# A change to a kernel

A Trainium2 kernel in Tile for eight cores. Each change is traced through the code before it is run; then its result is given, and at the end why.

## The inputs

From the reference program:

~~~python
kernel_name = 'mk_seq_postln_d1_jaxref_r8_254fb9'
_drawn_inputs = setup_float32
def setup_float32(seed: int=0):
    np.random.seed(seed)
    _w = jnp.asarray
    def _L0_attn_setup():
        import jax, jax.numpy as jnp
        import numpy as np
        NUM_HEADS = 16
        HIDDEN = 128
        HEAD = HIDDEN // NUM_HEADS
        key = jax.random.key(0)
        k1, k2 = jax.random.split(key)
        embeddings = jax.random.normal(k1, (4, 256, HIDDEN), dtype=jnp.float32)
        w_qkv = jax.random.normal(k2, (HIDDEN, 3 * HIDDEN), dtype=jnp.float32) * (1.0 / np.sqrt(HIDDEN))
        return {'embeddings': embeddings, 'w_qkv': w_qkv}
    _L0_attn_in = _L0_attn_setup()
    def _L0_ffn_setup():
        import jax, jax.numpy as jnp
        import numpy as np
        B, S, D = (2, 64, 128)
        E, K, I = (16, 8, 128)
        I_SH = 128
        ROUTE_SCALE = 2.826
        key = jax.random.key(0)
        ks = jax.random.split(key, 8)
        s = 0.02
        return {'x': jax.random.normal(ks[0], (B, S, D), dtype=jnp.float32), 'gate_w': jax.random.normal(ks[1], (E, D), dtype=jnp.float32) * s, 'expert_bias': jnp.zeros((E,), dtype=jnp.float32), 'w_gate': jax.random.normal(ks[2], (E, I, D), dtype=jnp.float32) * s, 'w_up': jax.random.normal(ks[3], (E, I, D), dtype=jnp.float32) * s, 'w_down': jax.random.normal(ks[4], (E, D, I), dtype=jnp.float32) * s, 'shared_gate_w': jax.random.normal(ks[5], (I_SH, D), dtype=jnp.float32) * s, 'shared_up_w': jax.random.normal(ks[6], (I_SH, D), dtype=jnp.float32) * s, 'shared_down_w': jax.random.normal(ks[7], (D, I_SH), dtype=jnp.float32) * s}
    _L0_ffn_in = _L0_ffn_setup()
    _d = {'L0_attn_embeddings': _L0_attn_in['embeddings'], 'L0_attn_w_qkv': _L0_attn_in['w_qkv'], 'L0_ffn_gate_w': _L0_ffn_in['gate_w'], 'L0_ffn_expert_bias': _L0_ffn_in['expert_bias'], 'L0_ffn_w_gate': _L0_ffn_in['w_gate'], 'L0_ffn_w_up': _L0_ffn_in['w_up'], 'L0_ffn_w_down': _L0_ffn_in['w_down'], 'L0_ffn_shared_gate_w': _L0_ffn_in['shared_gate_w'], 'L0_ffn_shared_up_w': _L0_ffn_in['shared_up_w'], 'L0_ffn_shared_down_w': _L0_ffn_in['shared_down_w']}
    _x0 = _d['L0_attn_embeddings']
    _d['L0_attn_embeddings'] = jax.random.normal(jax.random.fold_in(jax.random.key(0), 1), (8, 512, 128), dtype=_x0.dtype)
    del _x0
    return _d
def setup_float32(seed=0):
    import zlib
    import numpy as np
    out = dict(_drawn_inputs(seed))
    spreads = {'L0_ffn_expert_bias': (0.0, 0.8)}
    factors = {'L0_ffn_gate_w': 8.0,
     'L0_ffn_w_gate': 8.0,
     'L0_ffn_w_up': 8.0,
     'L0_ffn_w_down': 8.0,
     'L0_ffn_shared_gate_w': 8.0,
     'L0_ffn_shared_up_w': 8.0,
     'L0_ffn_shared_down_w': 8.0}
    for name, (base, spread) in spreads.items():
        noise = np.random.default_rng([zlib.crc32(name.encode()), seed]).standard_normal(out[name].shape)
        drawn = base * np.exp(spread * noise) if base else spread * noise
        out[name] = jnp.asarray(drawn.astype(out[name].dtype))
    for name, factor in factors.items():
        out[name] = (out[name] * factor).astype(out[name].dtype)
    return out
def setup_inputs():
    return {k: jnp.asarray(v).astype(jnp.bfloat16) for k, v in setup_float32(0).items()}
~~~

## The kernel

This version passes the check below.

~~~python
from contextlib import ExitStack
import numpy as np
import concourse.bass as bass
import concourse.tile as tile
from concourse import mybir
BF = mybir.dt.bfloat16
F32 = mybir.dt.float32
ALU = mybir.AluOpType
ACTF = mybir.ActivationFunctionType
D = 128
NB = 4
H = 16
HD = 8
E = 16
NT = 32
SCALE = 1.0 / float(np.sqrt(128.0))
ROUTE_SCALE = 2.826
EPS = 1e-5
LIM = 10.0
SENDS = ((0, 1), (2,), (3,))
UP_PLAN = (
    ((13, 0, 4), (15, 4, 2), (16, 6, 2), (17, 8, 2), (18, 10, 2), (19, 12, 2), (20, 14, 2)),
    ((21, 0, 4), (23, 4, 2), (24, 6, 2), (25, 8, 4), (26, 12, 4)),
    ((28, 0, 4), (29, 4, 4), (30, 8, 4), (31, 12, 4)),
)
EVAC_PLAN = ((13, 17, 18, 20), (21, 25, 26, 27), (28, 29, 30, 31))
def input_shard_spec():
    return {"L0_attn_embeddings": (("core_a", "core_b", "hbm"), None, None)}
def kernel(tc, ins, outs):
    nc = tc.nc
    x_in = ins["L0_attn_embeddings"]
    out = outs[0]
    with (
        tc.sbuf_pool(name="const", bufs=1) as cp,
        tc.sbuf_pool(name="work", bufs=2) as wp,
        tc.sbuf_pool(name="pexp", bufs=4) as pp,
        tc.psum_pool(name="psS", bufs=2) as psS,
        tc.psum_pool(name="psC", bufs=1) as psC,
        tc.psum_pool(name="psM", bufs=3) as psM,
        tc.tile_pool(name="dram", bufs=1, space=bass.MemoryType.DRAM) as dp,
        ExitStack() as order,
    ):
        order.enter_context(tc.manual_schedule())
        xT = cp.tile([128, 512], BF, name="xT")
        nc.sync.dma_start_transpose(out=xT[:], in_=x_in[0, :, :])
        wqkv = cp.tile([128, 3 * D], BF, name="wqkv")
        nc.scalar.dma_start(out=wqkv[:], in_=ins["L0_attn_w_qkv"][:, :])
        mask_np = np.zeros((128, 2 * H), np.float32)
        for p in range(128):
            mask_np[p, p // HD] = LIM
            mask_np[p, H + p // HD] = -LIM
        mask_t = nc.inline_tensor(mask_np, name="hmask")
        mask = cp.tile([128, 2 * H], F32, name="mask")
        nc.scalar.dma_start(out=mask[:], in_=mask_t[:, :])
        nc.scalar.preload_act_table_set("exp_and_others")
        x_tok = cp.tile([128, NB, D], BF, name="x_tok")
        gw = cp.tile([16, D], BF, name="gw")
        ebias16 = cp.tile([128, E], BF, name="ebias16")
        wT = {nm: cp.tile([128, E + 1, 128], BF, name="wT" + nm) for nm in "ugd"}
        for nm, key, skey in (
            ("u", "L0_ffn_w_up", "L0_ffn_shared_up_w"),
            ("g", "L0_ffn_w_gate", "L0_ffn_shared_gate_w"),
            ("d", "L0_ffn_w_down", "L0_ffn_shared_down_w"),
        ):
            nc.sync.dma_start_transpose(
                out=wT[nm][:, 0:E, :].rearrange("p e i -> p (e i)"),
                in_=ins[key][:, :, :].rearrange("e i d -> (e i) d"),
            )
            nc.sync.dma_start_transpose(out=wT[nm][:, E, :], in_=ins[skey][:, :])
            if nm == "u":
                nc.sync.dma_start(out=x_tok[:, 0:2, :], in_=x_in[0, 0:256, :].rearrange("(p b) d -> p b d", b=2))
                nc.sync.dma_start(out=x_tok[:, 2:4, :], in_=x_in[0, 256:512, :].rearrange("(b p) d -> p b d", p=128))
                nc.sync.dma_start(out=gw[:], in_=ins["L0_ffn_gate_w"][:, :])
                nc.sync.dma_start(out=ebias16[:], in_=ins["L0_ffn_expert_bias"][:].partition_broadcast(128))
        zt = cp.tile([128, 128], BF, name="zt")
        nc.vector.memset(zt[:], 0.0)
        idf = cp.tile([128, 128], F32, name="idf")
        idb = cp.tile([128, 128], BF, name="idb")
        mhalf = cp.tile([128, 1], F32, name="mhalf")
        nc.gpsimd.memset(idf[:], 1.0)
        nc.gpsimd.affine_select(
            out=idf[:], in_=idf[:], pattern=[[-1, 128]], compare_op=ALU.is_equal,
            fill=0.0, base=0, channel_multiplier=1,
        )
        nc.vector.tensor_copy(out=idb[:], in_=idf[:])
        nc.vector.memset(mhalf[:], -0.5)
        vaug = cp.tile([128, NB, H, HD + 1], BF, name="vaug")
        nc.vector.memset(vaug[:], 1.0)
        warm = psM.tile([128, 128], F32, tag="m", name="warm")
        def warmup(n):
            for i in range(n):
                nc.tensor.matmul(warm[:], lhsT=zt[:], rhs=zt[:], start=True, stop=True)
        warmup(24)
        xT01 = xT[:, 0:256].rearrange("p (t b) -> p b t", b=2)
        q_ps = psM.tile([128, 128], F32, tag="m", name="q_ps")
        nc.tensor.matmul(q_ps[:], lhsT=wqkv[:, 0:D], rhs=xT01[:, 0, :], start=True, stop=True)
        k_ps = psS.tile([128, 512], F32, tag="S", name="k_ps")
        nc.tensor.matmul(k_ps[:], lhsT=wqkv[:, D:2 * D], rhs=xT[:], start=True, stop=True)
        k2_ps = psS.tile([128, 512], F32, tag="S", name="k2_ps")
        nc.tensor.matmul(k2_ps[:], lhsT=wqkv[:, D:2 * D], rhs=xT[:], start=True, stop=True)
        q2_ps = psM.tile([128, 384], F32, tag="m", name="q2_ps")
        nc.tensor.matmul(q2_ps[:, 0:128], lhsT=wqkv[:, 0:D], rhs=xT01[:, 1, :], start=True, stop=True)
        nc.tensor.matmul(q2_ps[:, 128:384], lhsT=wqkv[:, 0:D], rhs=xT[:, 256:512], start=True, stop=True)
        warmup(5)
        v_ps = psM.tile([128, NB, D], F32, tag="m", name="v_ps")
        def emit_v():
            for b in range(NB):
                nc.tensor.matmul(
                    v_ps[:, b, :], lhsT=xT[:, b * 128:(b + 1) * 128], rhs=wqkv[:, 2 * D:3 * D], start=True, stop=True
                )
        kT = cp.tile([128, 512], BF, name="kT")
        qT = cp.tile([128, 512], BF, name="qT")
        kTm = [cp.tile([128, 512], BF, name=f"kTm{h}") for h in range(H)]
        def clip(dst, src):
            nc.vector.tensor_scalar(dst, src, LIM, -LIM, ALU.min, ALU.max)
        def kmask(h, src=None, eng=None):
            (eng or nc.vector).tensor_scalar(
                kTm[h][:], (kT if src is None else src)[:], mask[:, h:h + 1], mask[:, H + h:H + h + 1], ALU.min, ALU.max
            )
        clip(qT[:, 0:128], q_ps[:])
        kmask(0, k_ps)
        nc.scalar.activation(kT[:], k2_ps[:], ACTF.Copy)
        kmask(1)
        gwT = cp.tile([128, 16], F32, name="gwT")
        ebias = cp.tile([128, E], F32, name="ebias")
        x1 = [cp.tile([128, D], F32, name=f"x1_{b}") for b in range(NB)]
        x1T = cp.tile([128, 512], BF, name="x1T")
        uc = [cp.tile([128, E, 128], BF, name=f"uc{b}") for b in range(3)]
        us = {b: cp.tile([128, E, 128], BF, name=f"us{b}") for b in range(3)}
        cb = [cp.tile([128, E, 128], BF, name=f"cb{b}") for b in range(2)]
        widths = [len(g) * D + (2 if 0 in g else 0) for g in SENDS]
        mine = [cp.tile([128, w], BF, name=f"mine{k}") for k, w in enumerate(widths)]
        every = [cp.tile([128, 8, w], BF, name=f"every{k}") for k, w in enumerate(widths)]
        amax = cp.tile([128, 2], F32, name="amax")
        ones = cp.tile([128, 1], BF, name="ones")
        nc.gpsimd.memset(ones[:], 1.0)
        cdram = dp.tile([2, E, 128], BF, name="cdram")
        S_tiles, P_tiles, ctxs = {}, {}, {}
        def emit_S(n, gap=0):
            b, t = divmod(n, 8)
            S = psS.tile([128, 2, NB, 128], F32, tag="S", name="S")
            S_tiles[n] = S
            for ii in range(2):
                for kb in range(NB):
                    nc.tensor.matmul(
                        S[:, ii, kb, :], lhsT=kTm[2 * t + ii][:, kb * 128:(kb + 1) * 128],
                        rhs=qT[:, b * 128:(b + 1) * 128], start=True, stop=True,
                    )
                if ii == 0 and gap < 0:
                    emit_v()
        def emit_exp(n):
            P = pp.tile([128, 2, NB, 128], BF, tag="P", name="P")
            P_tiles[n] = P
            if n == 0:
                for ii in range(2):
                    nc.scalar.activation(P[:, ii, :, :], S_tiles[n][:, ii, :, :], ACTF.Exp, scale=SCALE)
            else:
                nc.scalar.activation(P[:], S_tiles[n][:], ACTF.Exp, scale=SCALE)
        def emit_ctx(n):
            b, t = divmod(n, 8)
            if t == 0:
                ctxs[b] = psC.tile([128, H, HD + 1], F32, tag="c", name="ctx")
            P = P_tiles.pop(n)
            for ii in range(2):
                for kb in range(NB):
                    nc.tensor.matmul(
                        ctxs[b][:, 2 * t + ii, :], lhsT=P[:, ii, kb, :], rhs=vaug[:, kb, 2 * t + ii, :],
                        start=(t == 0 and ii == 0 and kb == 0),
                        stop=(t == 7 and ii == 1 and kb == NB - 1),
                        skip_group_check=True,
                    )
        st_ = {}
        def rstd_of(mv):
            ve = wp.tile([128, 1], F32, tag="ve", name="ve")
            nc.gpsimd.tensor_scalar(ve[:], mv[:, 1:2], EPS, None, ALU.add)
            r = wp.tile([128, 1], F32, tag="r", name="rstd")
            nc.gpsimd.tensor_tensor(r[:], ve[:], mhalf[:], ALU.pow)
            return r
        between = {}
        def ln1_ops(b):
            ctx = ctxs[b]
            rec = wp.tile([128, H], F32, tag="rec", name="rec")
            at = wp.tile([128, H, HD], F32, tag="at", name="at")
            y = wp.tile([128, D], F32, tag="y", name="y")
            st = wp.tile([128, 6], F32, tag="st", name="st")
            mv = wp.tile([128, 2], F32, tag="mv", name="mv")
            yield nc.vector.reciprocal(rec[:], ctx[:, :, HD])
            yield nc.vector.tensor_tensor(
                at[:], ctx[:, :, 0:HD], rec[:].unsqueeze(2).broadcast_to([128, H, HD]), ALU.mult
            )
            for f in between.pop(b, ()):
                f()
            yield nc.vector.tensor_tensor(y[:], at[:].rearrange("p h d -> p (h d)"), x_tok[:, b, :], ALU.add)
            yield nc.vector.bn_stats(st[:], y[:])
            yield nc.vector.bn_aggr(mv[:], st[:])
            st_[b] = dict(y=y, mv=mv, r=rstd_of(mv))
        def ln1_a(b):
            for _ in ln1_ops(b):
                pass
        def alternate(*chains):
            live = list(chains)
            while live:
                for c in list(live):
                    if next(c, live) is live:
                        live.remove(c)
        def ln1_b(b):
            s = st_[b]
            nc.vector.tensor_scalar(x1[b][:], s["y"][:], s["mv"][:, 0:1], s["r"][:], ALU.subtract, ALU.mult)
        def ln1_c(b, warm=0):
            xp = psM.tile([128, 128], F32, tag="m", name="xp")
            for i in range(warm):
                nc.tensor.matmul(xp[:], lhsT=zt[:], rhs=zt[:], start=True, stop=True)
            nc.tensor.transpose(xp[:], x1[b][:], idf[:])
            x1Tf = wp.tile([128, 128], F32, tag="x1Tf", name="x1Tf")
            nc.vector.tensor_copy(out=x1T[:, b * 128:(b + 1) * 128], in_=xp[:])
            nc.vector.tensor_copy(out=x1Tf[:], in_=xp[:])
            st_[b]["x1Tf"] = x1Tf
        def gate_a(b):
            gp = psM.tile([128, E], F32, tag="m", name="gp")
            nc.tensor.matmul(gp[:], lhsT=st_[b]["x1Tf"][:], rhs=gwT[:], start=True, stop=True)
            st_[b]["gp"] = gp
        def gate_b(b, silu, part=None):
            if part != 1:
                gp = st_[b]["gp"]
                ex = wp.tile([128, E], F32, tag="ex", name="ex")
                e1 = wp.tile([128, E], F32, tag="e1", name="e1")
                if not silu:
                    gm = wp.tile([128, E], F32, tag="gm", name="gm")
                    nc.vector.tensor_scalar(gm[:], gp[:], -80.0, None, ALU.max)
                    st_[b]["gm"] = gm
                else:
                    nc.vector.tensor_scalar_add(e1[:], gp[:], 1e-12)
                    nc.scalar.activation(ex[:], e1[:], ACTF.Silu)
                st_[b]["ex"], st_[b]["e1"] = ex, e1
                if part == 0:
                    return
            for _ in gate_ops(b, silu):
                pass
        def gate_exp(b):
            nc.scalar.activation(st_[b]["ex"][:], st_[b]["gm"][:], ACTF.Exp, scale=-1.0)
        def gate_ops(b, silu, g=None):
            g = g or st_[b]
            ex, e1 = g["ex"], g["e1"]
            s = wp.tile([128, E], F32, tag="s", name="s")
            sel = wp.tile([128, E], F32, tag="sel", name="sel")
            m8 = wp.tile([128, 8], F32, tag="m8", name="m8")
            rep = wp.tile([128, E], F32, tag="rep", name="rep")
            w = wp.tile([128, E], F32, tag="w", name="w")
            sw = wp.tile([128, 1], F32, tag="sw", name="sw")
            rs = wp.tile([128, 1], F32, tag="rs", name="rs")
            c = wp.tile([128, E], BF, tag="c", name="c")
            if not silu:
                yield nc.vector.tensor_scalar_add(e1[:], ex[:], 1.0)
                yield nc.vector.reciprocal(s[:], e1[:])
            else:
                rg = wp.tile([128, E], F32, tag="rg", name="rg")
                yield nc.vector.reciprocal(rg[:], e1[:])
                yield nc.vector.tensor_tensor(s[:], ex[:], rg[:], ALU.mult)
            yield nc.vector.tensor_tensor(sel[:], s[:], ebias[:], ALU.add)
            yield nc.vector.max(m8[:], sel[:])
            yield nc.vector.match_replace(rep[:], m8[:], sel[:], -3.0e38)
            yield nc.vector.scalar_tensor_tensor(w[:], rep[:], -2.9e38, s[:], ALU.is_lt, ALU.mult, accum_out=sw[:])
            yield nc.vector.reciprocal(rs[:], sw[:])
            yield nc.vector.tensor_scalar(c[:], w[:], rs[:], ROUTE_SCALE, ALU.mult, ALU.mult)
            g["c"] = c
        def gate_dma(b):
            ct = psM.tile([16, 128], BF, tag="m", name="ct")
            nc.tensor.transpose(ct[:], st_[b]["c"][:], idb[:])
            cT = wp.tile([16, 128], BF, tag="cT", name="cT")
            nc.vector.tensor_copy(out=cT[:], in_=ct[:])
            nc.sync.dma_start(out=cdram[b, :, :], in_=cT[:])
            nc.sync.dma_start(
                out=cb[b][:], in_=cdram[b, :, :].rearrange("e t -> (e t)").partition_broadcast(128)
            )
        def gate_pe(b, half):
            cbp = psM.tile([128, 8, 128], BF, tag="m", name="cbp")
            c = st_[b]["c"]
            for i in range(8):
                e = 8 * half + i
                nc.tensor.transpose(cbp[:, i, :], c[:, e:e + 1].broadcast_to([128, 128]), idb[:])
            return cbp
        def up_mm(b, e0, n, pool, tag):
            ps = pool.tile([128, n, 128], F32, tag=tag, name="u_ps")
            for i in range(n):
                nc.tensor.matmul(
                    ps[:, i, :], lhsT=wT["u"][:, e0 + i, :], rhs=x1T[:, b * 128:(b + 1) * 128], start=True, stop=True
                )
            return ps
        up_cur = {}
        def up_mms(b, e0, n):
            if e0 % 4 == 0:
                up_cur[b, e0 // 4] = psM.tile([128, 4, 128], F32, tag="m", name="u_ps")
            ps = up_cur[b, e0 // 4]
            for i in range(n):
                nc.tensor.matmul(
                    ps[:, e0 % 4 + i, :], lhsT=wT["u"][:, e0 + i, :], rhs=x1T[:, b * 128:(b + 1) * 128],
                    start=True, stop=True,
                )
        def up_evac(b, k):
            nc.vector.tensor_copy(out=us[b][:, 4 * k:4 * k + 4, :], in_=up_cur[b, k][:])
        def ucmul(b, half, eng):
            r = slice(8 * half, 8 * half + 8)
            eng.tensor_tensor(uc[b][:, r, :], us[b][:, r, :], cb[b][:, r, :], ALU.mult)
        def gwt():
            gw_ps = psM.tile([128, 16], BF, tag="m", name="gw_ps")
            nc.tensor.transpose(gw_ps[:], gw[:], idb[0:16, 0:16])
            nc.vector.tensor_copy(out=gwT[:], in_=gw_ps[:])
            nc.vector.tensor_copy(out=ebias[:], in_=ebias16[:])
        mid = {n: [] for n in range(NT)}
        post = {n: [] for n in range(NT)}
        def qk_range():
            nc.vector.tensor_reduce(amax[:, 0:1], qT[:], mybir.AxisListType.X, ALU.max, apply_absolute_value=True)
            nc.vector.tensor_reduce(amax[:, 1:2], kT[:], mybir.AxisListType.X, ALU.max, apply_absolute_value=True)
            worst = cp.tile([128, 1], F32, name="worst")
            nc.vector.tensor_tensor(worst[:], amax[:, 0:1], amax[:, 1:2], ALU.max)
            w0 = len(SENDS[0]) * D
            nc.vector.tensor_scalar(mine[0][:, w0:w0 + 2], worst[:].broadcast_to([128, 2]), LIM, None, ALU.is_lt)
        post[0].append(lambda: clip(qT[:, 128:512], q2_ps[:]))
        post[6].append(gwt)
        post[7].append(qk_range)
        for b in range(3):
            n0, late = 8 * (b + 1), int(b < 2)
            post[n0].append(lambda b=b: ln1_a(b))
            post[n0 + 2].append(lambda b=b: ln1_b(b))
            (mid[n0 + 4] if late else post[n0 + 3]).append(lambda b=b: ln1_c(b))
            mid[n0 + 4 + late].append(lambda b=b: gate_a(b))
            post[n0 + 4 + late].append(lambda b=b: gate_b(b, False, part=0))
            post[n0 + 5 + late].append(lambda b=b: gate_exp(b))
            if b < 2:
                post[n0 + 5 + late].append(lambda b=b: [None for _ in gate_ops(b, False)])
        for b, plan in enumerate(UP_PLAN):
            for n, e0, ne in plan:
                post[n].insert(0, lambda b=b, e0=e0, ne=ne: up_mms(b, e0, ne))
        for b, plan in enumerate(EVAC_PLAN):
            for k, n in enumerate(plan):
                post[n].append(lambda b=b, k=k: up_evac(b, k))
        post[22].append(lambda: ucmul(0, 0, nc.gpsimd))
        post[25].append(lambda: ucmul(0, 1, nc.gpsimd))
        post[29].append(lambda: ucmul(1, 1, nc.gpsimd))
        for b in range(2):
            between[b + 1] = [lambda b=b: gate_dma(b)]
        g2_ops = []
        def gate2_start():
            g2_ops.append(gate_ops(2, False))
            for _ in range(4):
                next(g2_ops[0])
        post[30].append(gate2_start)
        FF = [(b, e0) for b in range(NB) for e0 in (0, 8)]
        g_t, sg_t, h_t, y_t = {}, {}, {}, {}
        def emit_g(m):
            b, e0 = FF[m]
            g = psS.tile([128, 8, 128], F32, tag="S", name="g")
            for i in range(8):
                nc.tensor.matmul(g[:, i, :], lhsT=wT["g"][:, e0 + i, :], rhs=x1T[:, b * 128:(b + 1) * 128], start=True, stop=True)
            g_t[m] = g
        def emit_silu(m):
            sg = wp.tile([128, 8, 128], BF, tag="sg8", name="sg", bufs=4)
            nc.scalar.activation(sg[:], g_t[m][:], ACTF.Silu)
            sg_t[m] = sg
        def emit_h(m, eng):
            b, e0 = FF[m]
            h = wp.tile([128, 8, 128], BF, tag="h8", name="h", bufs=4)
            eng.tensor_tensor(h[:], sg_t[m][:], uc[b][:, e0:e0 + 8, :], ALU.mult)
            h_t[m] = h
        def emit_res(b):
            nc.tensor.matmul(y_t[b], lhsT=idf[:], rhs=x1[b][:], start=(b == 0), stop=False, skip_group_check=True)
        def emit_d(m):
            b, e0 = FF[m]
            for i in range(8):
                nc.tensor.matmul(
                    y_t[b], lhsT=h_t[m][:, i, :], rhs=wT["d"][:, e0 + i, :], start=False, stop=(m == 7 and i == 7),
                    skip_group_check=True,
                )
        hs = cp.tile([128, 512], BF, name="hs")
        def emit_ds(b):
            nc.tensor.matmul(
                y_t[b], lhsT=hs[:, b * 128:(b + 1) * 128], rhs=wT["d"][:, E, :], start=False, stop=False,
                skip_group_check=True,
            )
        def shared_mm(nm):
            ps = psM.tile([128, 512], F32, tag="m", name="s_ps")
            nc.tensor.matmul(ps[:], lhsT=wT[nm][:, E, :], rhs=x1T[:], start=True, stop=True)
            return ps
        def ln2(b):
            z = y_t[b]
            st = wp.tile([128, 6], F32, tag="st", name="st2")
            nc.vector.bn_stats(st[:], z[:])
            mv = wp.tile([128, 2], F32, tag="mv", name="mv2")
            nc.vector.bn_aggr(mv[:], st[:])
            r = rstd_of(mv)
            st_[b] = dict(mv=mv, r=r)
            if b < 3:
                nmr = wp.tile([128, 1], F32, tag="nmr", name="nmr")
                nc.gpsimd.tensor_scalar(nmr[:], mv[:, 0:1], r[:], -1.0, ALU.mult, ALU.mult)
                st_[b]["nmr"] = nmr
        def ln2_b(b):
            k = [i for i, g in enumerate(SENDS) if b in g][0]
            j = SENDS[k].index(b)
            dst = mine[k][:, j * D:(j + 1) * D]
            if b < 3:
                nc.scalar.activation(dst, y_t[b][:], ACTF.Identity, bias=st_[b]["nmr"][:], scale=st_[b]["r"][:])
            else:
                nc.vector.tensor_scalar(dst, y_t[b][:], st_[b]["mv"][:, 0:1], st_[b]["r"][:], ALU.subtract, ALU.mult)
        emit_S(0, gap=-1)
        for n in range(NT):
            emit_exp(n)
            if n == 0:
                for h in range(2, 6):
                    kmask(h)
                nc.vector.tensor_copy(
                    out=vaug[:, :, :, 0:HD], in_=v_ps[:].rearrange("p b (h d) -> p b h d", h=H)
                )
                for h in range(6, H):
                    kmask(h)
            if n + 1 < NT:
                emit_S(n + 1)
            else:
                emit_g(0)
            for f in mid[n]:
                f()
            if n >= 1:
                emit_ctx(n - 1)
            for f in post[n]:
                f()
        sgs = cp.tile([128, 512], BF, name="sgs")
        def cmul2(half, p):
            r = slice(8 * half, 8 * half + 8)
            nc.vector.tensor_tensor(uc[2][:, r, :], us[2][:, r, :], p[:], ALU.mult)
        sharing = ExitStack()
        def open_share(dst):
            return sharing.enter_context(
                tc.collective(
                    replica_groups=[list(range(8))], shared_outs=[e[:] for e in dst], sems=len(SENDS)
                )
            )
        def send(cc, dst, k):
            inc = cc.remote_dma_broadcast_einops(
                dst[k][:], mine[k][:], remote_sem=cc.sems[k], repeat="R p f -> S p R f"
            )
            cc.wait_inc(cc.sems[k], inc, acquire=[dst[k][:]])
        def store(src, k, engs):
            g = SENDS[k]
            n = 8 // len(engs)
            for i, eng in enumerate(engs):
                rs = slice(n * i, n * i + n)
                if k == 0:
                    dst = out[rs, 0:256, :].rearrange("r (p b) d -> p r (b d)", b=2)
                else:
                    dst = out[rs, 128 * g[0]:128 * g[0] + 128, :].rearrange("r p d -> p r d")
                eng.dma_start(out=dst, in_=src[k][:, rs, 0:len(g) * D])
        emit_ctx(NT - 1)
        emit_g(1)
        alternate(ln1_ops(3), g2_ops[0])
        emit_silu(0)
        emit_silu(1)
        xp = psM.tile([128, 128], F32, tag="m", name="xp")
        Y = psC.tile([128, NB, D], F32, tag="c", name="Y")
        for b in range(NB):
            y_t[b] = Y[:, b, :]
        for b in range(3):
            emit_res(b)
        for i in range(6):
            nc.tensor.matmul(xp[:], lhsT=zt[:], rhs=zt[:], start=True, stop=True)
        c2 = [gate_pe(2, 0), gate_pe(2, 1)]
        ucmul(1, 0, nc.vector)
        ln1_b(3)
        cmul2(0, c2[0])
        emit_g(2)
        emit_silu(2)
        emit_h(0, nc.gpsimd)
        nc.tensor.transpose(xp[:], x1[3][:], idf[:])
        x1Tf = wp.tile([128, 128], F32, tag="x1Tf", name="x1Tf")
        nc.vector.tensor_copy(out=x1T[:, 384:512], in_=xp[:])
        nc.vector.tensor_copy(out=x1Tf[:], in_=xp[:])
        st_[3]["x1Tf"] = x1Tf
        emit_g(3)
        emit_silu(3)
        gate_a(3)
        cmul2(1, c2[1])
        gate_b(3, True, part=0)
        emit_h(1, nc.vector)
        g3 = gate_ops(3, True)
        next(g3)
        emit_g(4)
        emit_silu(4)
        emit_h(2, nc.gpsimd)
        emit_g(5)
        gs, uss = shared_mm("g"), shared_mm("u")
        emit_res(3)
        emit_h(3, nc.vector)
        next(g3)
        next(g3)
        emit_silu(5)
        nc.scalar.activation(sgs[:], gs[:], ACTF.Silu)
        emit_d(1)
        emit_g(6)
        emit_h(4, nc.vector)
        next(g3)
        next(g3)
        emit_silu(6)
        emit_d(0)
        emit_g(7)
        emit_h(5, nc.vector)
        next(g3)
        next(g3)
        emit_silu(7)
        u3 = [up_mm(3, 0, 8, psS, "S")]
        nc.vector.tensor_tensor(hs[:], sgs[:], uss[:], ALU.mult)
        for _ in g3:
            pass
        c3 = [gate_pe(3, 0)]
        emit_ds(0)
        emit_ds(1)
        emit_d(3)
        emit_d(2)
        c3.append(gate_pe(3, 1))
        ln2(0)
        hp = [wp.tile([128, 8, 128], BF, tag="hp", name="hp") for k in range(2)]
        u3.append(up_mm(3, 8, 8, psS, "S"))
        u3hi = wp.tile([128, 8, 128], BF, tag="u3hi", name="u3hi")
        nc.scalar.activation(u3hi[:], u3[1][:], ACTF.Copy)
        nc.vector.tensor_tensor(hp[0][:], sg_t[6][:], u3[0][:], ALU.mult)
        ln2_b(0)
        ln2(1)
        ln2_b(1)
        cc = open_share(every)
        send(cc, every, 0)
        def h3(k):
            h = wp.tile([128, 8, 128], BF, tag="h8", name="h", bufs=4)
            nc.vector.tensor_tensor(h[:], hp[k][:], c3[k][:], ALU.mult)
            h_t[6 + k] = h
        h3(0)
        emit_ds(2)
        emit_ds(3)
        emit_d(4)
        emit_d(5)
        nc.vector.tensor_tensor(hp[1][:], sg_t[7][:], u3hi[:], ALU.mult)
        h3(1)
        ln2(2)
        ln2_b(2)
        emit_d(6)
        emit_d(7)
        send(cc, every, 1)
        ln2(3)
        ln2_b(3)
        send(cc, every, 2)
        sharing.close()
        store(every, 0, (nc.sync,))
        store(every, 1, (nc.sync,))
        store(every, 2, (nc.sync, nc.scalar))
        fl_ps = psM.tile([1, 8], F32, tag="m", name="fl_ps")
        nc.tensor.matmul(fl_ps[:], lhsT=ones[:], rhs=every[0][:, :, widths[0] - 2], start=True, stop=True)
        fl = cp.tile([1, 1], mybir.dt.int32, name="fl")
        with nc.allow_low_precision("a count of at most 1024"):
            nc.vector.tensor_reduce(fl[:], fl_ps[:], mybir.AxisListType.X, ALU.add)
        n_safe = nc.values_load(fl[0:1, 0:1], min_val=0, max_val=1024)
        order.close()
        def exact_ctx(b):
            ctxs[b] = psC.tile([128, H, HD + 1], F32, tag="c", name="ctx")
            for h in range(H):
                S = psS.tile([128, 512], F32, tag="S", name="Sx")
                nc.tensor.matmul(S[:], lhsT=qT[:, b * 128:(b + 1) * 128], rhs=kTm[h][:], start=True, stop=True)
                mx = wp.tile([128, 1], F32, tag="mx", name="mx")
                nc.vector.tensor_reduce(mx[:], S[:], mybir.AxisListType.X, ALU.max)
                nm = wp.tile([128, 1], F32, tag="nm", name="nm")
                nc.vector.tensor_scalar(nm[:], mx[:], -SCALE, None, ALU.mult)
                P = pp.tile([128, 512], BF, tag="Px", name="Px")
                nc.scalar.activation(P[:], S[:], ACTF.Exp, bias=nm[:], scale=SCALE)
                pt = psM.tile([128, NB, 128], BF, tag="m", name="pt")
                for kb in range(NB):
                    nc.tensor.transpose(pt[:, kb, :], P[:, kb * 128:(kb + 1) * 128], idb[:])
                PT = pp.tile([128, NB, 128], BF, tag="PT", name="PT")
                nc.vector.tensor_copy(out=PT[:], in_=pt[:])
                for kb in range(NB):
                    nc.tensor.matmul(
                        ctxs[b][:, h, :], lhsT=PT[:, kb, :], rhs=vaug[:, kb, h, :],
                        start=(h == 0 and kb == 0), stop=(h == H - 1 and kb == NB - 1), skip_group_check=True,
                    )
        def exact_ffn(b):
            y_t[b] = psC.tile([128, D], F32, tag="c", name="yp")
            rhs = x1T[:, b * 128:(b + 1) * 128]
            nc.tensor.matmul(y_t[b][:], lhsT=idf[:], rhs=x1[b][:], start=True, stop=False)
            for e in range(E + 1):
                gu = psS.tile([128, 2, 128], F32, tag="S", name="gu")
                nc.tensor.matmul(gu[:, 0, :], lhsT=wT["g"][:, e, :], rhs=rhs, start=True, stop=True)
                nc.tensor.matmul(gu[:, 1, :], lhsT=wT["u"][:, e, :], rhs=rhs, start=True, stop=True)
                sg = wp.tile([128, 128], BF, tag="sgx", name="sgx")
                nc.scalar.activation(sg[:], gu[:, 0, :], ACTF.Silu)
                hx = wp.tile([128, 128], BF, tag="hx", name="hx")
                nc.vector.tensor_tensor(hx[:], sg[:], gu[:, 1, :], ALU.mult)
                if e < E:
                    cbx = psM.tile([128, 128], BF, tag="m", name="cbx")
                    nc.tensor.transpose(cbx[:], st_[b]["c"][:, e:e + 1].broadcast_to([128, 128]), idb[:])
                    hc = wp.tile([128, 128], BF, tag="hcx", name="hcx")
                    nc.vector.tensor_tensor(hc[:], hx[:], cbx[:], ALU.mult)
                    hx = hc
                nc.tensor.matmul(y_t[b][:], lhsT=hx[:], rhs=wT["d"][:, e, :], start=False, stop=(e == E))
        with tc.If(n_safe != 1024):
            p_ps = psS.tile([128, 512], F32, tag="S", name="p_ps")
            for b in range(2):
                nc.tensor.matmul(p_ps[:, b * 128:(b + 1) * 128], lhsT=wqkv[:, 0:D], rhs=xT01[:, b, :], start=True, stop=True)
            nc.tensor.matmul(p_ps[:, 256:512], lhsT=wqkv[:, 0:D], rhs=xT[:, 256:512], start=True, stop=True)
            nc.vector.tensor_copy(out=qT[:], in_=p_ps[:])
            for h in range(H):
                nc.vector.tensor_scalar(kTm[h][:], kT[:], mask[:, h:h + 1], 1.0 / LIM, ALU.mult, ALU.mult)
            for b in range(NB):
                exact_ctx(b)
                ln1_a(b)
                ln1_b(b)
                ln1_c(b)
                gate_a(b)
                gate_b(b, False, part=0)
                gate_exp(b)
                gate_b(b, False, part=1)
                exact_ffn(b)
                ln2(b)
                ln2_b(b)
            again = [cp.tile([128, 8, w], BF, name=f"again{k}") for k, w in enumerate(widths)]
            cc = open_share(again)
            for k in range(len(SENDS)):
                send(cc, again, k)
            sharing.close()
            for k in range(len(SENDS)):
                store(again, k, (nc.sync,))
~~~

## The check

Each version is built for the chip and then run in the instruction-level simulator with its race detector on. The run must end, and the outputs must be finite and agree with the reference within bounds. A version can fail by a data race, a semaphore race, a deadlock, NaN or inf, wrong values, a read of memory that it has not written, or a refusal by the build. The simulator fills memory that was never written with NaN and refuses most reads of bytes that still belong to an earlier tile. Tile gives a tile its slot at its first write; tiles of one tag take their slots in the order in which the code first writes them, while other ready work may be reordered; a deadlock over slots is found when the kernel is built.

## Change 1, to the kernel above

~~~diff
--- before.py
+++ after.py
@@ -21,7 +21,7 @@
 UP_PLAN = (
     ((13, 0, 4), (15, 4, 2), (16, 6, 2), (17, 8, 2), (18, 10, 2), (19, 12, 2), (20, 14, 2)),
     ((21, 0, 4), (23, 4, 2), (24, 6, 2), (25, 8, 4), (26, 12, 4)),
-    ((28, 0, 4), (29, 4, 4), (30, 8, 4), (31, 12, 4)),
+    ((28, 0, 4), (29, 4, 4), (30, 8, 4)),
 )
 EVAC_PLAN = ((13, 17, 18, 20), (21, 25, 26, 27), (28, 29, 30, 31))
 def input_shard_spec():
@@ -340,11 +340,11 @@
         for b in range(2):
             between[b + 1] = [lambda b=b: gate_dma(b)]
         g2_ops = []
-        def gate2_start():
-            g2_ops.append(gate_ops(2, False))
-            for _ in range(4):
-                next(g2_ops[0])
-        post[30].append(gate2_start)
+        post[29].append(lambda: g2_ops.append(gate_ops(2, False)))
+        for n, k in ((29, 3), (30, 2), (31, 2)):
+            post[n].append(lambda k=k: [next(g2_ops[0]) for _ in range(k)])
+        mid[31].append(lambda: up_mms(2, 12, 4))
+        post[31].append(lambda: emit_g(0))
         FF = [(b, e0) for b in range(NB) for e0 in (0, 8)]
         g_t, sg_t, h_t, y_t = {}, {}, {}, {}
         def emit_g(m):
@@ -362,21 +362,18 @@
             h = wp.tile([128, 8, 128], BF, tag="h8", name="h", bufs=4)
             eng.tensor_tensor(h[:], sg_t[m][:], uc[b][:, e0:e0 + 8, :], ALU.mult)
             h_t[m] = h
-        def emit_res(b):
-            nc.tensor.matmul(y_t[b], lhsT=idf[:], rhs=x1[b][:], start=(b == 0), stop=False, skip_group_check=True)
+        def emit_res(b, pool, tag):
+            y_t[b] = pool.tile([128, D], F32, tag=tag, name="yp")
+            nc.tensor.matmul(y_t[b][:], lhsT=idf[:], rhs=x1[b][:], start=True, stop=False)
         def emit_d(m):
             b, e0 = FF[m]
             for i in range(8):
                 nc.tensor.matmul(
-                    y_t[b], lhsT=h_t[m][:, i, :], rhs=wT["d"][:, e0 + i, :], start=False, stop=(m == 7 and i == 7),
-                    skip_group_check=True,
+                    y_t[b][:], lhsT=h_t[m][:, i, :], rhs=wT["d"][:, e0 + i, :], start=False, stop=(m % 2 == 1 and i == 7)
                 )
         hs = cp.tile([128, 512], BF, name="hs")
         def emit_ds(b):
-            nc.tensor.matmul(
-                y_t[b], lhsT=hs[:, b * 128:(b + 1) * 128], rhs=wT["d"][:, E, :], start=False, stop=False,
-                skip_group_check=True,
-            )
+            nc.tensor.matmul(y_t[b][:], lhsT=hs[:, b * 128:(b + 1) * 128], rhs=wT["d"][:, E, :], start=False, stop=False)
         def shared_mm(nm):
             ps = psM.tile([128, 512], F32, tag="m", name="s_ps")
             nc.tensor.matmul(ps[:], lhsT=wT[nm][:, E, :], rhs=x1T[:], start=True, stop=True)
@@ -414,8 +411,6 @@
                     kmask(h)
             if n + 1 < NT:
                 emit_S(n + 1)
-            else:
-                emit_g(0)
             for f in mid[n]:
                 f()
             if n >= 1:
@@ -450,32 +445,30 @@
                 eng.dma_start(out=dst, in_=src[k][:, rs, 0:len(g) * D])
         emit_ctx(NT - 1)
         emit_g(1)
-        alternate(ln1_ops(3), g2_ops[0])
+        for _ in g2_ops[0]:
+            pass
+        for _ in ln1_ops(3):
+            pass
         emit_silu(0)
         emit_silu(1)
-        xp = psM.tile([128, 128], F32, tag="m", name="xp")
-        Y = psC.tile([128, NB, D], F32, tag="c", name="Y")
-        for b in range(NB):
-            y_t[b] = Y[:, b, :]
-        for b in range(3):
-            emit_res(b)
-        for i in range(6):
-            nc.tensor.matmul(xp[:], lhsT=zt[:], rhs=zt[:], start=True, stop=True)
         c2 = [gate_pe(2, 0), gate_pe(2, 1)]
+        xg = psC.tile([128, 128 + E], F32, tag="c", name="xg")
+        for i in range(8):
+            nc.tensor.matmul(xg[:, 0:128], lhsT=zt[:], rhs=zt[:], start=True, stop=True)
         ucmul(1, 0, nc.vector)
+        cmul2(0, c2[0])
         ln1_b(3)
-        cmul2(0, c2[0])
         emit_g(2)
         emit_silu(2)
         emit_h(0, nc.gpsimd)
-        nc.tensor.transpose(xp[:], x1[3][:], idf[:])
+        nc.tensor.transpose(xg[:, 0:128], x1[3][:], idf[:])
         x1Tf = wp.tile([128, 128], F32, tag="x1Tf", name="x1Tf")
-        nc.vector.tensor_copy(out=x1T[:, 384:512], in_=xp[:])
-        nc.vector.tensor_copy(out=x1Tf[:], in_=xp[:])
-        st_[3]["x1Tf"] = x1Tf
+        nc.vector.tensor_copy(out=x1Tf[:], in_=xg[:, 0:128])
+        nc.vector.tensor_copy(out=x1T[:, 384:512], in_=xg[:, 0:128])
         emit_g(3)
         emit_silu(3)
-        gate_a(3)
+        nc.tensor.matmul(xg[:, 128:128 + E], lhsT=x1Tf[:], rhs=gwT[:], start=True, stop=True)
+        st_[3]["gp"] = xg[:, 128:128 + E]
         cmul2(1, c2[1])
         gate_b(3, True, part=0)
         emit_h(1, nc.vector)
@@ -484,61 +477,64 @@
         emit_g(4)
         emit_silu(4)
         emit_h(2, nc.gpsimd)
+        gs, uss = shared_mm("g"), shared_mm("u")
         emit_g(5)
-        gs, uss = shared_mm("g"), shared_mm("u")
-        emit_res(3)
         emit_h(3, nc.vector)
         next(g3)
         next(g3)
         emit_silu(5)
         nc.scalar.activation(sgs[:], gs[:], ACTF.Silu)
-        emit_d(1)
+        emit_res(0, psC, "c")
+        emit_d(0)
         emit_g(6)
-        emit_h(4, nc.vector)
         next(g3)
         next(g3)
         emit_silu(6)
-        emit_d(0)
+        emit_h(4, nc.gpsimd)
         emit_g(7)
+        emit_res(1, psM, "m")
         emit_h(5, nc.vector)
         next(g3)
         next(g3)
         emit_silu(7)
-        u3 = [up_mm(3, 0, 8, psS, "S")]
-        nc.vector.tensor_tensor(hs[:], sgs[:], uss[:], ALU.mult)
         for _ in g3:
             pass
+        nc.vector.tensor_tensor(hs[:], sgs[:], uss[:], ALU.mult)
+        u3 = [up_mm(3, 0, 8, psS, "S")]
+        emit_ds(0)
+        emit_d(1)
+        ln2(0)
+        emit_ds(1)
+        emit_d(2)
+        emit_d(3)
         c3 = [gate_pe(3, 0)]
-        emit_ds(0)
-        emit_ds(1)
-        emit_d(3)
-        emit_d(2)
-        c3.append(gate_pe(3, 1))
-        ln2(0)
         hp = [wp.tile([128, 8, 128], BF, tag="hp", name="hp") for k in range(2)]
         u3.append(up_mm(3, 8, 8, psS, "S"))
+        emit_res(3, psM, "m")
+        emit_ds(3)
+        ln2_b(0)
         u3hi = wp.tile([128, 8, 128], BF, tag="u3hi", name="u3hi")
         nc.scalar.activation(u3hi[:], u3[1][:], ACTF.Copy)
         nc.vector.tensor_tensor(hp[0][:], sg_t[6][:], u3[0][:], ALU.mult)
-        ln2_b(0)
         ln2(1)
         ln2_b(1)
+        c3.append(gate_pe(3, 1))
         cc = open_share(every)
         send(cc, every, 0)
         def h3(k):
             h = wp.tile([128, 8, 128], BF, tag="h8", name="h", bufs=4)
             nc.vector.tensor_tensor(h[:], hp[k][:], c3[k][:], ALU.mult)
             h_t[6 + k] = h
-        h3(0)
+        emit_res(2, psC, "c")
         emit_ds(2)
-        emit_ds(3)
         emit_d(4)
         emit_d(5)
+        h3(0)
+        emit_d(6)
         nc.vector.tensor_tensor(hp[1][:], sg_t[7][:], u3hi[:], ALU.mult)
         h3(1)
         ln2(2)
         ln2_b(2)
-        emit_d(6)
         emit_d(7)
         send(cc, every, 1)
         ln2(3)
~~~

### Trace

1. Hunks in order.
 - `UP_PLAN` row 2 loses `(31, 12, 4)`.
 - `gate2_start` becomes steps of 3, 2 and 2 in `post[29..31]`. `up_mms(2, 12, 4)` goes to `mid[31]`, `emit_g(0)` to `post[31]` (tags `m` and `S`).
 - `emit_res` takes a pool and makes its own accumulator `yp`. `emit_d` and `emit_ds` lose `skip_group_check`, and `stop` becomes `m % 2 == 1 and i == 7`.
 - The loop's `else: emit_g(0)` goes.
 - `alternate` becomes two loops.
 - `xp` and `Y` go; `xg` (tag `c`, 144 fp32 = 576 B, one bank) replaces `xp` and holds the gate product.
 - The tail is reordered: `emit_d`, `emit_ds`, `emit_h`, `ln2`, `gate_pe` and `emit_res` move; `emit_h(4)` moves to gpsimd.

2. Gate steps. `gate_ops(2, False)` yields 8 times: add, reciprocal, sel, max, match_replace, the accumulating multiply, reciprocal, scale. 3 + 2 + 2 = 7 run in the loop, and `for _ in g2_ops[0]: pass` runs the eighth and reaches `g["c"] = c`. `gate_exp(2)` sits in `post[29]` ahead of the first step because it was appended earlier, so `ex` has its writer. `gate_pe(2, 0)` reads `c` after that loop.

3. Up tile. Is `up_cur[2, 3]` written before `up_evac(2, 3)`? `mid[31]` runs before `post[31]`, and `e0 % 4 == 0` makes the tile there. `emit_g` is defined below the lambda but before the loop runs. Tag `S` has 2 slots: `emit_g(0)` needs S[30], read by `emit_exp(30)`, and `emit_g(1)` needs S[31], read by `emit_exp(31)`. Both reads are earlier.

4. Tag `c`, 1 slot: ctx(3), `xg`, `yp`(0), `yp`(2). ctx(3) is last read by the `at` multiply in `ln1_ops(3)`, emitted before `xg`'s first matmul. `xg` is last read by `gate_b(3, True, part=0)`, before `emit_res(0, psC, "c")`. `yp`(0) is last read by `ln2(0)` and `ln2_b(0)`, before `emit_res(2, psC, "c")`, and its last matmul is in `emit_d(1)`. No release comes after its taker here.

5. `xg` shares a bank between the transpose and the gate matmul. The gate's `start=True` clears bits and not data, as the Trainium skill's PSUM page states, so columns 0 to 127 survive. `x1T`'s copy, now second, can still be pending when the gate matmul into the same bank is ready. Tile orders two engines on one bank of one tensor, so this is ordered. `gp[:]` slices an access pattern, as `y_t[b][:]` did over `Y`.

6. Tag `m`, 3 slots: u(2,1), u(2,2), u(2,3), c2a, c2b, gs, uss, `yp`(1), c3a, `yp`(3), c3b, `fl_ps`. `yp`(1) needs c2b back: `cmul2(1, c2[1])` is earlier. c3a needs gs: the `sgs` Silu is earlier. `yp`(3) needs uss: the `hs` multiply is earlier. c3b needs `yp`(1): `ln2_b(1)` is directly before it. `fl_ps` needs c3a: `h3(0)`. Every release is emitted before its taker.

7. Tag `S` in the tail: g2 to g7, then both `u3`. g(k) needs `emit_silu(k-2)`, always emitted earlier; `u3[0]` needs silu(6) and `u3[1]` needs silu(7). Tag `sg8`, 4 slots: sg4 to sg7 need `emit_h(0)` to `emit_h(3)`, each earlier than the Silu that takes its slot.

8. Tag `h8`, `bufs=4`. The new emission order is h0, h1, h2, h3, `emit_d(0)`, h4 (gpsimd), h5 (vector), the rest of `g3`, `hs`, `u3[0]`, `emit_ds(0)`, `emit_d(1)`. h0 to h3 fill four slots. `emit_d(0)` reads `h_t[0]` and frees one, which h4 takes. Which slot does h5 take? h1, h2, h3 and h4 are live. Their readers are `emit_d(1)`, `emit_d(2)`, `emit_d(3)` and `emit_d(4)`, all emitted later. Five tiles are wanted with four slots.

9. Can PE reach `emit_d(1)` while h5 waits? The queue has `emit_ds(0)` in front of it, and `emit_ds(0)` has `lhsT=hs[:, ...]`. `hs` is written by `nc.vector.tensor_tensor(hs[:], sgs[:], uss[:], ALU.mult)`, which stands after `emit_h(5, nc.vector)` on the vector queue. The cycle is: h5 waits for h1's slot, h1's slot for `emit_d(1)`, `emit_d(1)` stands behind `emit_ds(0)`, `emit_ds(0)` waits for `hs`, and `hs` stands behind h5.

10. Did the old order avoid it? There `emit_d(1)` preceded `emit_h(4)` and `emit_d(0)` preceded `emit_h(5)`, so both slots were free by emission order before `hs` or `emit_ds(0)`. The move of `emit_d(1)` below `emit_ds(0)` removes that release.

11. Could reordering break the cycle? If `hs` were hoisted above h5, PE could reach `emit_d(1)`. But this region is under `order.enter_context(tc.manual_schedule())`, closed only at `order.close()` after the stores. Its name says the written order is the schedule, though its body is not printed. The Trainium skill gives the vector queue as strict FIFO, and matmuls as starting and completing in program order, so the queues do not break the cycle at run time either.

12. The remaining places. `emit_res` has `start=True` per bank, and d(0)/ds(0)/d(1), ds(1)/d(2)/d(3), ds(2)/d(4)/d(5) and ds(3)/d(6)/d(7) each end at an odd m. `emit_ds(3)` follows `emit_res(3)`. h(4) on gpsimd reads `sg` and `uc[2]`, both SBUF, which is legal. `h3(0)` needs h2, freed by the earlier `emit_d(2)`.

13. Weighing. Values, banks and operands hold on the printed lines. The one fault is the fifth live `h8` tile in a four-slot tag, closed into a cycle by `hs` and `emit_ds(0)`; it does not depend on timing if the written order is kept. The forecast is that the slot deadlock is reported when the kernel is built. The reserve is that the scheduler might hoist `hs`.

Verdict before the run: it deadlocks (chance of passing: 13 in 100).

### Result

The version deadlocked.

~~~text
concourse.bass_interp.DeadlockException: Deadlock detected!
Tile h_1278 (needed by I-1279, InstTensorTensor from kernel.py::363) is waiting for a slot of tag 'h8' of pool 'work' (bufs=4); all of that tag's slots are held by h_1197, h_1220, h_1235, h_1265.
If the tiles on a line above must be live at the same time, raise bufs= for their tag or give some of them another tag.
Core 0, ins I-1280, InstTensorScalarPtr from kernel.py::262 deadlocked waiting for instruction I-1279, InstTensorTensor from kernel.py::363 to start in instruction I-1280
Core 0, ins I-1281, InstReciprocal from kernel.py::263 deadlocked waiting for instruction I-1280, InstTensorScalarPtr from kernel.py::262 to complete in instruction I-1281
Core 0, ins I-1284, InstTensorScalarPtr from kernel.py::264 deadlocked waiting for instruction I-1281, InstReciprocal from kernel.py::263 to complete in instruction I-1284
Core 0, ins I-1284, InstTensorScalarPtr from kernel.py::264 deadlocked waiting for instruction I-1280, InstTensorScalarPtr from kernel.py::262 to complete in instruction I-1284
Core 0, ins I-1285, InstTensorTensor from kernel.py::502 deadlocked waiting for instruction I-1284, InstTensorScalarPtr from kernel.py::264 to start in instruction I-1285
Core 0, ins I-1295, InstMatmult from kernel.py::376 deadlocked waiting for instruction I-1285, InstTensorTensor from kernel.py::502 to complete in instruction I-1295
Core 0, ins I-1296, InstMatmult from kernel.py::371 deadlocked waiting for instruction I-1295, InstMatmult from kernel.py::376 to start in instruction I-1296
Core 0, ins I-1297, InstMatmult from kernel.py::371 deadlocked waiting for instruction I-1296, InstMatmult from kernel.py::371 to start in instruction I-1297
Core 0, ins I-1298, InstMatmult from kernel.py::371 deadlocked waiting for instruction I-1297, InstMatmult from kernel.py::371 to start in instruction I-1298
Core 0, ins I-1299, InstMatmult from kernel.py:
~~~

## Trying a fix

Steps 8 to 10 found this fault: `h_1278` is h5, held out by h1 to h4 (`h_1197` to `h_1265`), while `emit_ds(0)` (I-1295) waits for `hs` (I-1285). Moving h5 below `emit_d(1)` cures it within `bufs=4`, keeping the accumulation group's order; the message is cut.

~~~diff
--- before.py
+++ after.py
@@ -494,5 +494,4 @@
         emit_g(7)
         emit_res(1, psM, "m")
-        emit_h(5, nc.vector)
         next(g3)
         next(g3)
@@ -504,4 +503,5 @@
         emit_ds(0)
         emit_d(1)
+        emit_h(5, nc.vector)
         ln2(0)
         emit_ds(1)
~~~

The vector queue now reaches `hs` without needing h1's slot, so `emit_ds(0)` and `emit_d(1)` run and free it for h5. Its reader `emit_d(5)` stays later. h2 and h3 are read before `h3(0)`, so four slots suffice, and sg5 is not replaced before the tail's end. No space is added. The remaining risk is a fault hidden behind the deadlock, such as the `xg` slice or a group check; the recount finds none. Chance of passing: 86 in 100.

The patched version passed the check.

The run confirms that moving `emit_h(5, nc.vector)` below `emit_d(1)` removes the deadlock and that the check finds no second fault; the patched version was not run on a chip. The patch cures the fault and keeps the rest of the change. It gives up h5's place before the last gate steps. With four slots h5 had to wait for the reads of h1 in `emit_d(1)` in any case. Another possible cure is `bufs=5` for `h8`, in both `emit_h` and `h3`, not run here.

## Why change 1 failed

A tile's first write waits for a slot of its tag, as the message says. The message also shows the written order kept on the vector engine and on PE: I-1280 waits for I-1279 to start, and I-1296 waits for I-1295 to start. So the read that frees the slot must not depend on work queued behind that write.

Before the change `emit_d(1)` preceded `emit_h(4, nc.vector)` and `emit_d(0)` preceded `emit_h(5, nc.vector)`. Two slots were therefore released by reads that did not need `hs`.

On a chip. The build stops while the instructions are being ordered, so no program exists and nothing reaches a chip.

The trace in hindsight. The forecast was right and the cause was the real one. Steps 8 and 9 decided it. Recounted: the 3 + 2 + 2 gate steps, `xg` at 576 B, and the slot orders of tags `c`, `m`, `S` and `sg8` agree with the code. Step 11 rested on the name `manual_schedule`, whose body is not printed; the result settles that `hs` was not hoisted above h5. That the remaining places hold for the check is supported by the patched version, which passed with h5 alone moved.

To carry over. When consumers of a rotating tag are moved later under a hand-written schedule, count the live tiles at each new write, and check whether the read that would free a slot depends, through its data or its place in a queue, on work queued behind the blocked write.
